# A change to a kernel

A Trainium2 kernel in raw Bass. Each change is traced through the code before it is run; then its result is given, and at the end why.

## The kernel

This version passes the check below.

~~~python
from contextlib import ExitStack
import concourse.bass as bass
from concourse import mybir
F32 = mybir.dt.float32
F32R = mybir.dt.float32r
I32 = mybir.dt.int32
ALU = mybir.AluOpType
ACT = mybir.ActivationFunctionType
AX = mybir.AxisListType
P = 128
W_SLOTS = 4
F32_CHUNKS = 1
LORA_SCALE = 32.0 / 16.0
WARM_UP = 13
MARK = 3.0e38
SBUF_FROM, SBUF_TO = 16512, 229344
B00, B10, B11, T1, T2, T4, T3 = range(7)
S1, S2, S3 = range(3)
def adaln_ffn_kernel(nc, xT, x, ids, wT, a_t, base_t, b_t, router_t, base_b, router_b, expert_map, out):
    NB, _, KC, T = xT.shape
    OC = wT.shape[1]
    D = KC * P
    NT = T // P
    ER = b_t.shape[0]
    NR = expert_map.shape[0]
    E = (NR + 1) // 2
    R = ER // E
    AR = ER + NR + 1
    KH = KC // 2
    NP = 96
    NH = (D - NP) // 2
    PL = AR + NP
    DH = D // 2
    HALF = NP // 2
    N1, PLAIN, N2 = slice(0, NH), slice(NH, NH + NP), slice(NH + NP, D)
    H1, H2 = slice(0, DH), slice(DH, D)
    AT1, AT2 = slice(0, NH), slice(HALF, DH)
    assert 2 * PL <= 512 and DH <= 512 and OC == 2 * KH and NT == 2 and NB >= 4
    ORDER = [o for j in range(KH) for o in (j, j + KH)]
    PLAIN_ORDER = [*range(KH - 1), *range(KH, KC - 1), KH - 1, KC - 1]
    PIECES = 2
    KP = KC // PIECES
    with ExitStack() as ctx:
        def sem(name):
            return ctx.enter_context(nc.semaphore(name))
        spot = [SBUF_FROM]
        def sb(name, shape, dt=F32, over=None):
            size = 4
            for n in shape[1:]:
                size *= n
            offset = spot[0] if over is None else over
            if over is None:
                spot[0] += (size + 31) // 32 * 32
                assert spot[0] <= SBUF_TO, (name, spot[0])
            return nc.alloc_sbuf_tensor_at(name, shape, dt, offset=offset)
        def split_pair(name, shape):
            hi = sb(name + "_hi", shape, F32R)
            at = spot[0]
            lo = sb(name + "_lo", shape, F32R)
            return sb(name + "_raw", shape, F32, over=at), hi, lo
        at_w = spot[0]
        w_raw, w_hi, w_lo = split_pair("w", [P, W_SLOTS, KC, P])
        s_hi = sb("s_hi", [P, 3, KH, P], F32R, over=at_w + 2 * 4 * KC * P)
        s_lo = sb("s_lo", [P, 3, KH, P], F32R, over=at_w + (W_SLOTS + 2) * 4 * KC * P)
        at_x = spot[0]
        x_split = sb("x_split", [P, KC, 2, T], F32R)
        x_raw = sb("x_raw", [P, KC, 2, T], over=at_x)
        at_pl = spot[0]
        pl_split = sb("pl_split", [P, KC, 2, PL], F32R)
        pl_hi, pl_lo = pl_split[:, :, 0, :], pl_split[:, :, 1, :]
        pl_raw = sb("pl_raw", [P, KC, 2, PL], over=at_pl)[:, :, 1, :]
        at_st = spot[0]
        st_raw, st_hi, st_lo = split_pair("st", [P, KH, 7, NH])
        hi_raw = sb("hi_raw", [P, KH, 7, NH], over=at_st)
        at_b = spot[0]
        b_split = sb("b_split", [P, 2, D], F32R)
        b_hi, b_lo = b_split[:, 0, :], b_split[:, 1, :]
        b_raw = sb("b_raw", [P, D], over=at_b + 4 * D)
        a_raw = sb("a_raw", [P, KC, ER], over=at_b)
        y_hi = sb("y_hi", [P, KC, T], F32R)
        at_y = spot[0]
        y_lo = sb("y_lo", [P, KC, T], F32R)
        y_sum = sb("y_sum", [P, KC, T], over=at_y)
        s4_tmp = sb("s4_tmp", [P, KC, T], over=at_y - 4 * KC * T)
        bias = sb("bias", [P, D])
        at_res = spot[0]
        res = sb("res", [P, NT, D])
        x0_raw = sb("x0_raw", [P, KC, T], over=at_res)
        early_raw = [sb(f"early_raw{i}", [P, KC, P], over=at_st + i * 4 * 7 * NH) for i in range(OC - W_SLOTS)]
        at_hwt = spot[0]
        hwt_hi = sb("hwt_hi", [P, NT, P], F32R)
        hwt_lo = sb("hwt_lo", [P, NT, P], F32R)
        hw = sb("hw", [P, NT, ER], over=at_hwt)
        by_expert = sb("by_expert", [P, NT, E, NR], over=at_hwt + 4 * NT * P)
        router_raw = sb("router_raw", [P, KC, NR], over=at_hwt)
        ident = sb("ident", [P, P])
        ids_sb = sb("ids_sb", [1, NB], I32)
        router_bias = sb("router_bias", [P, NR])
        at_maps = spot[0]
        map_i = sb("map_i", [P, NR], I32, over=at_maps)
        map_f = sb("map_f", [P, NR], over=at_maps + 64)
        logits = sb("logits", [P, NT, NR])
        expert_mask = sb("expert_mask", [P, E, NR])
        at_shift = spot[0]
        shift = sb("shift", [P, NT, NR])
        picked = sb("picked", [P, NT, NR], over=at_shift)
        row_max = sb("row_max", [P, NT])
        prob = sb("prob", [P, NT, NR])
        row_sum = sb("row_sum", [P, NT])
        inv_sum = sb("inv_sum", [P, NT])
        top8 = sb("top8", [P, NT, 8])
        marked = sb("marked", [P, NT, NR])
        gate = sb("gate", [P, NT, E])
        gate_n = sb("gate_n", [P, NT, E])
        ar_sum = sb("ar_sum", [P, NT, AR])
        def bank(name, shape):
            return ctx.enter_context(nc.psum_tensor(name, shape, F32))
        y_ps = bank("y_ps", [P, 2, 512])
        pl_ps = bank("pl_ps", [P, NT, 512])
        x_ps = bank("x_ps", [P, 512])
        s_ps = bank("s_ps", [P, 3, 512])
        z_ps, w_ps, v_ps = (s_ps[:, i, :] for i in range(3))
        ids_in = sem("ids_in")
        x0_in = sem("x0_in")
        w0_in = sem("w0_in")
        x_in = [sem(f"x_in{h}") for h in range(2)]
        w_in = [sem(f"w_in{s}") for s in range(W_SLOTS)]
        early_in = [sem(f"early_in{i}") for i in range(OC - W_SLOTS)]
        ar_in = sem("ar_in")
        pl_in = [sem(f"pl_in{h}") for h in range(2)]
        r00_in = sem("r00_in")
        r01_in = sem("r01_in")
        r10_in = sem("r10_in")
        r11_in = sem("r11_in")
        b_in = sem("b_in")
        small_in = sem("small_in")
        bias_in = sem("bias_in")
        res_in = [sem(f"res_in{t}") for t in range(NT)]
        stored = [sem(f"stored{t}") for t in range(NT)]
        stored_first = [sem(f"stored_first{t}") for t in range(NT)]
        x0_hi_done = sem("x0_hi_done")
        x0_lo_done = sem("x0_lo_done")
        x_hi_done = sem("x_hi_done")
        x_lo_done = sem("x_lo_done")
        w_hi_done = sem("w_hi_done")
        w_lo_done = sem("w_lo_done")
        ar_hi_done = sem("ar_hi_done")
        ar_lo_done = sem("ar_lo_done")
        pl_hi_done = sem("pl_hi_done")
        pl_lo_done = sem("pl_lo_done")
        blocks_hi_done = sem("blocks_hi_done")
        blocks_lo_done = sem("blocks_lo_done")
        t1_done = sem("t1_done")
        t2_in = sem("t2_in")
        t3_in = sem("t3_in")
        t4_in = sem("t4_in")
        t1_hi_done = sem("t1_hi_done")
        t2_hi_done = sem("t2_hi_done")
        t3_hi_done = sem("t3_hi_done")
        t4_hi_done = sem("t4_hi_done")
        t_lo_done = sem("t_lo_done")
        b_hi_done = sem("b_hi_done")
        b_lo_done = sem("b_lo_done")
        pad_done = sem("pad_done")
        ident_done = sem("ident_done")
        y_ps_done = sem("y_ps_done")
        y_part_done = sem("y_part_done")
        y_sum_done = sem("y_sum_done")
        y_hi_done = sem("y_hi_done")
        y_lo_done = sem("y_lo_done")
        s1_done = sem("s1_done")
        s_done = sem("s_done")
        s_hi_done = sem("s_hi_done")
        s_lo_done = sem("s_lo_done")
        s4_part_done = sem("s4_part_done")
        s4_done = sem("s4_done")
        s4_hi_done = sem("s4_hi_done")
        s4_lo_done = sem("s4_lo_done")
        ar_done = sem("ar_done")
        ar_part_done = sem("ar_part_done")
        ar_sum_done = sem("ar_sum_done")
        p1_done = sem("p1_done")
        p1_added = sem("p1_added")
        shifted = sem("shifted")
        exp_done = sem("exp_done")
        hw_done = sem("hw_done")
        hwt_done = sem("hwt_done")
        hwt_hi_done = sem("hwt_hi_done")
        hwt_lo_done = sem("hwt_lo_done")
        x_ps_done = sem("x_ps_done")
        z_ps_done = sem("z_ps_done")
        w_ps_done = sem("w_ps_done")
        v_ps_done = sem("v_ps_done")
        x_added = sem("x_added")
        z_added = sem("z_added")
        w_added = sem("w_added")
        v_added = sem("v_added")
        pl_part_added = sem("pl_part_added")
        pl_added = sem("pl_added")
        res_biased = sem("res_biased")
        chain_done = sem("chain_done")
        gate_done = sem("gate_done")
        mask_done = sem("mask_done")
        block = ctx.enter_context(nc.Block())
        def w_uses(b, c):
            if isinstance(b, int) and b == 0:
                return 1
            return (OC // W_SLOTS) * b + c // W_SLOTS - (1 if c % W_SLOTS == 0 else 0)
        def split(b, c):
            return OC * b + c - F32_CHUNKS + 1
        def pair(j):
            return slice(j, j + KH + 1, KH)
        def x_adds(b, i):
            return 4 * b + i - 3
        def z_adds(b, i):
            return 2 * b + i - 1
        @block.sync
        def _(sp):
            sp.dma_start(ids_sb[:, :], ids).then_inc(ids_in, 16)
            def adapter(b):
                return sp.value_load(ids_sb[0:1, bass.ds(b, 1)], min_val=0, max_val=wT.shape[0] - 1)
            def load_w(a, c):
                sp.dma_start(w_raw[:, c % W_SLOTS, :, :],
                             wT[bass.ds(a, 1), ORDER[c]].rearrange("a p k o -> (a p) k o")).then_inc(w_in[c % W_SLOTS], 16)
            def load_x(b, first=False):
                for h in range(2):
                    k = slice(h * KH, (h + 1) * KH)
                    src = xT[b, :, k, :] if first else xT[bass.ds(b, 1), :, k, :].rearrange("b p k t -> (b p) k t")
                    sp.dma_start(x_raw[:, k, 1, :], src).then_inc(x_in[h], 16)
            def load_plain(h):
                k = slice(h * KH, (h + 1) * KH)
                sp.dma_start(pl_raw[:, k, AR:PL], base_t[:, k, PLAIN]).then_inc(pl_in[h], 16)
            def load_block(dst, half, cols, landed):
                sp.dma_start(dst, base_t[:, half * KH:(half + 1) * KH, cols]).then_inc(landed, 16)
            def load_res(b, t, first=False):
                if not first:
                    if isinstance(b, int) and b == 1:
                        sp.wait_ge(stored_first[t], 16)
                    else:
                        sp.wait_ge(stored[t], 16 * (b - 1))
                sp.dma_start(res[:, t, :], x[b, t * P:(t + 1) * P, :] if first else
                             x[bass.ds(b, 1), t * P:(t + 1) * P, :].rearrange("b p d -> (b p) d")).then_inc(res_in[t], 16)
            def store(b, t, cols):
                dst = out[b, t * P:(t + 1) * P, cols] if isinstance(b, int) else \
                    out[bass.ds(b, 1), t * P:(t + 1) * P, cols].rearrange("b p d -> (b p) d")
                sp.dma_start(dst, res[:, t, cols]).then_inc(stored[t], 16)
            def store_element(b, last=False):
                sp.wait_ge(z_added, z_adds(b, 2))
                store(b, 0, slice(0, D))
                if last:
                    sp.wait_ge(v_added, b + 1)
                    store(b, 1, H2)
                sp.wait_ge(x_added, x_adds(b, 4))
                store(b, 1, H1 if last else slice(0, D))
            def stage1_loads(b, this, nxt, last=False):
                for c in range(OC):
                    if c + W_SLOTS < OC or (not last and c < W_SLOTS + 2):
                        sp.wait_ge(y_ps_done, OC * b + c + 1)
                        load_w(this if c + W_SLOTS < OC else nxt, (c + W_SLOTS) % OC)
                    if c in (3, 4):
                        load_res(b, c - 3)
            def stage2_moves(b, nxt):
                sp.wait_ge(y_ps_done, OC * b + OC)
                load_x(b + 1)
                sp.wait_ge(w_ps_done, b + 1)
                for c in (2, 3):
                    load_w(nxt, c)
                store_element(b)
            sp.wait_ge(ids_in, 16)
            id0 = adapter(0)
            sp.dma_start(w_raw[:, 0, :, :], wT[bass.ds(id0, 1), 0].rearrange("a p k o -> (a p) k o")).then_inc(w0_in, 16)
            for c in range(1, W_SLOTS):
                load_w(id0, c)
            for i in range(OC - W_SLOTS):
                sp.dma_start(early_raw[i][:, :, :], wT[bass.ds(id0, 1), ORDER[W_SLOTS + i]].rearrange("a p k o -> (a p) k o")).then_inc(early_in[i], 16)
            sp.dma_start(a_raw[:, :, :], a_t).then_inc(ar_in, 16)
            sp.dma_start(router_raw[:, :, :], router_t).then_inc(ar_in, 16)
            for h in range(2):
                load_plain(h)
            load_block(hi_raw[:, :, T4, :], 0, N1, r00_in)
            load_block(hi_raw[:, :, T3, :], 0, N2, r01_in)
            load_block(st_raw[:, :, T4, :], 1, N1, r10_in)
            load_block(st_raw[:, :, T3, :], 1, N2, r11_in)
            for src, dst in ((expert_map, map_i), (router_b, router_bias)):
                sp.dma_start(dst[:, :], src.rearrange("(a n) -> a n", a=1).to_broadcast([P, src.shape[0]])).then_inc(small_in, 16)
            sp.dma_start(b_raw[:, :], b_t).then_inc(b_in, 16)
            sp.dma_start(bias[:, :], base_b.rearrange("(a n) -> a n", a=1).to_broadcast([P, D])).then_inc(bias_in, 16)
            sp.wait_ge(y_ps_done, F32_CHUNKS)
            sp.wait_ge(x0_lo_done, PIECES)
            for t in range(NT):
                load_res(0, t, first=True)
            id1 = adapter(1)
            for c in range(W_SLOTS):
                sp.wait_ge(y_ps_done, W_SLOTS + c + 1)
                load_w(id1, c)
            load_x(1, first=True)
            id2 = adapter(2)
            stage1_loads(1, id1, id2)
            with sp.Fori(1, NB - 2) as b:
                nxt, after = adapter(b + 1), adapter(b + 2)
                stage2_moves(b, nxt)
                stage1_loads(b + 1, nxt, after)
            final = adapter(NB - 1)
            stage2_moves(NB - 2, final)
            stage1_loads(NB - 1, final, None, last=True)
            store_element(NB - 1, last=True)
            sp.wait_ge(stored[0], 16 * (NB - 1))
            sp.wait_ge(stored[1], 16 * NB)
        @block.scalar
        def _(act):
            def evacuate(b, c):
                act.wait_ge(y_ps_done, OC * b + c + 1)
                nc.scalar.copy(y_sum[:, ORDER[c], :], y_ps[:, c % 2, T:2 * T]).then_inc(y_part_done, 1)
            def make_y_hi(b, j):
                act.wait_ge(y_sum_done, OC * b + 2 * j + 2)
                nc.scalar.copy(y_hi[:, pair(j), :], y_sum[:, pair(j), :]).then_inc(y_hi_done, 1)
            def adapter_hi(b, c):
                act.wait_ge(w_in[c % W_SLOTS], 16 * w_uses(b, c))
                nc.scalar.copy(w_hi[:, c % W_SLOTS, :, :], w_raw[:, c % W_SLOTS, :, :]).then_inc(w_hi_done, 1)
            def early_hi(c):
                act.wait_ge(early_in[c - W_SLOTS], 16)
                if c - W_SLOTS >= F32_CHUNKS:
                    act.wait_ge(y_ps_done, c - W_SLOTS + 1)
                nc.scalar.copy(w_hi[:, c % W_SLOTS, :, :], early_raw[c - W_SLOTS][:, :, :]).then_inc(w_hi_done, 1)
            def sums_hi(b):
                act.wait_ge(s_done, KH * b)
                nc.scalar.copy(s_hi[:, :, :, :], s_ps[:, :, :].rearrange("p s (j t) -> p s j t", t=P)).then_inc(s_hi_done, 1)
            def ar_part(b):
                act.wait_ge(ar_done, 2 * b + 2)
                nc.scalar.copy(ar_sum[:, :, :], pl_ps[:, :, PL:PL + AR]).then_inc(ar_part_done, 1)
            def make_x_hi(b):
                for h in range(2):
                    k = slice(h * KH, (h + 1) * KH)
                    act.wait_ge(x_in[h], 16 * b)
                    nc.scalar.copy(x_split[:, k, 0, :], x_raw[:, k, 1, :]).then_inc(x_hi_done, 1)
            def fourth_hi(b):
                act.wait_ge(s4_done, b)
                nc.scalar.copy(y_hi[:, 0:KH, P:T], y_sum[:, 0:KH, P:T]).then_inc(s4_hi_done, 1)
            def exponential(b):
                act.wait_ge(shifted, b + 1)
                nc.scalar.activation(prob[:, :, :], shift[:, :, :], ACT.Exp).then_inc(exp_done, 1)
            def make_hwt_hi(b):
                act.wait_ge(hwt_done, b + 1)
                nc.scalar.copy(hwt_hi[:, :, :], v_ps[:, 0:T].rearrange("p (t n) -> p t n", n=P)).then_inc(hwt_hi_done, 1)
            def ar_hi():
                act.wait_ge(ar_in, 32)
                nc.scalar.copy(pl_hi[:, :, 0:ER], a_raw[:, :, :]).then_inc(ar_hi_done, 1)
                nc.scalar.copy(pl_hi[:, :, ER:ER + NR], router_raw[:, :, :]).then_inc(ar_hi_done, 1)
            def plain_hi(h):
                k = slice(h * KH, (h + 1) * KH)
                act.wait_ge(pl_in[h], 16)
                nc.scalar.copy(pl_hi[:, k, AR:PL], pl_raw[:, k, AR:PL]).then_inc(pl_hi_done, 1)
            def block_hi(block_of, src):
                nc.scalar.copy(st_hi[:, :, block_of, :], src).then_inc(blocks_hi_done, 1)
            def element(b, last=False):
                for c in range(OC):
                    if not last or c + 2 < OC:
                        adapter_hi(b, c + 2)
                    evacuate(b, c)
                    if c % 2:
                        make_y_hi(b, c // 2)
                    if isinstance(b, int) and b == 1 and c == 6:
                        act.wait_ge(t4_in, 16)
                        nc.scalar.copy(st_hi[:, :, T4, :], st_raw[:, :, T4, :]).then_inc(t4_hi_done, 1)
                sums_hi(b)
                if isinstance(b, int) and b == 1:
                    act.wait_ge(t3_in, 16)
                    nc.scalar.copy(st_hi[:, :, T3, :], st_raw[:, :, T3, :]).then_inc(t3_hi_done, 1)
                ar_part(b)
                exponential(b)
                if not last:
                    make_x_hi(b + 1)
                make_hwt_hi(b)
                fourth_hi(b)
            act.dma_start(x0_raw[:, :, :], xT[0]).then_inc(x0_in, 16)
            for j in range(PIECES):
                k = slice(j * KP, (j + 1) * KP)
                act.wait_ge(x0_in, 16)
                nc.scalar.copy(x_split[:, k, 0, :], x0_raw[:, k, :]).then_inc(x0_hi_done, 1)
            for c in range(F32_CHUNKS, W_SLOTS):
                adapter_hi(0, c)
            for c in range(W_SLOTS, W_SLOTS + F32_CHUNKS):
                early_hi(c)
            for c in range(OC):
                if c >= F32_CHUNKS:
                    evacuate(0, c)
                if c % 2:
                    make_y_hi(0, c // 2)
                if F32_CHUNKS <= c < OC - W_SLOTS:
                    early_hi(c + W_SLOTS)
                if c == 4:
                    ar_hi()
                if c in (5, 6):
                    plain_hi(c - 5)
                if c == 6:
                    act.wait_ge(r00_in, 16)
                    act.wait_ge(w_lo_done, split(0, OC - 1))
                    block_hi(B00, hi_raw[:, :, T4, :])
            act.wait_ge(r10_in, 16)
            block_hi(B10, st_raw[:, :, T4, :])
            ar_part(0)
            act.wait_ge(t1_done, 1)
            nc.scalar.copy(st_hi[:, :, T1, :], st_raw[:, :, T2, :]).then_inc(t1_hi_done, 1)
            act.wait_ge(r11_in, 16)
            block_hi(B11, st_raw[:, :, T3, :])
            exponential(0)
            act.wait_ge(b_in, 16)
            act.wait_ge(ar_lo_done, 2)
            nc.scalar.copy(b_hi[:, :], b_raw[:, :]).then_inc(b_hi_done, 1)
            make_x_hi(1)
            make_hwt_hi(0)
            for c in (OC, OC + 1):
                adapter_hi(0, c)
            act.wait_ge(t2_in, 16)
            nc.scalar.copy(st_hi[:, :, T2, :], st_raw[:, :, T2, :]).then_inc(t2_hi_done, 1)
            element(1)
            with act.Fori(2, NB - 1) as b:
                element(b)
            element(NB - 1, last=True)
        @block.vector
        def _(dve):
            def adapter_lo(b, c):
                s = c % W_SLOTS
                dve.wait_ge(w_hi_done, split(b, c))
                nc.vector.tensor_tensor(w_lo[:, s, :, :], w_raw[:, s, :, :], w_hi[:, s, :, :], ALU.subtract).then_inc(w_lo_done, 1)
            def early_lo(c):
                dve.wait_ge(w_hi_done, split(0, c))
                dve.wait_ge(y_ps_done, c - W_SLOTS + 1)
                nc.vector.tensor_tensor(w_lo[:, c % W_SLOTS, :, :], early_raw[c - W_SLOTS][:, :, :], w_hi[:, c % W_SLOTS, :, :],
                                        ALU.subtract).then_inc(w_lo_done, 1)
            def make_x_lo(b):
                for h in range(2):
                    k = slice(h * KH, (h + 1) * KH)
                    dve.wait_ge(x_hi_done, 2 * (b - 1) + h + 1)
                    nc.vector.tensor_tensor(x_split[:, k, 1, :], x_raw[:, k, 1, :], x_split[:, k, 0, :],
                                            ALU.subtract).then_inc(x_lo_done, 1)
            def make_y_sum(b, c):
                dve.wait_ge(y_part_done, split(b, c))
                o = ORDER[c]
                nc.vector.tensor_tensor(y_sum[:, o, :], y_ps[:, c % 2, 0:T], y_sum[:, o, :], ALU.add).then_inc(y_sum_done, 1)
            def make_y_lo(b, j):
                dve.wait_ge(y_hi_done, KH * b + j + 1)
                nc.vector.tensor_tensor(y_lo[:, pair(j), :], y_sum[:, pair(j), :], y_hi[:, pair(j), :],
                                        ALU.subtract).then_inc(y_lo_done, 1)
            def sums(b, j):
                y00, y10, y11 = y_sum[:, j, 0:P], y_sum[:, j, P:T], y_sum[:, j + KH, P:T]
                s1, s2, s3 = (s_ps[:, i, j * P:(j + 1) * P] for i in (S1, S2, S3))
                dve.wait_ge(y_sum_done, OC * b + 2 * j + 2)
                nc.vector.tensor_tensor(s1, y10, y11, ALU.subtract).then_inc(s1_done, 1)
                nc.vector.tensor_tensor(s3, y00, y10, ALU.subtract)
                dve.wait_ge(s1_done, KH * (b - 1) + j + 1)
                nc.vector.tensor_tensor(s2, s1, y00, ALU.subtract).then_inc(s_done, 1)
            def sums_lo(b):
                dve.wait_ge(s_hi_done, b)
                nc.vector.tensor_tensor(s_lo[:, :, :, :], s_ps[:, :, :].rearrange("p s (j t) -> p s j t", t=P), s_hi[:, :, :, :],
                                        ALU.subtract).then_inc(s_lo_done, 1)
            def fourth(b):
                dve.wait_ge(ar_done, 2 * b + 1)
                dve.wait_ge(s_lo_done, b)
                nc.vector.tensor_tensor(y_sum[:, 0:KH, P:T], y_hi[:, KH:KC, 0:P], s_hi[:, S2, :, :], ALU.add).then_inc(s4_part_done, 1)
                nc.vector.tensor_tensor(s4_tmp[:, 0:KH, P:T], y_lo[:, KH:KC, 0:P], s_lo[:, S2, :, :], ALU.add).then_inc(s4_part_done, 1)
                dve.wait_ge(s4_part_done, 2 * b)
                nc.vector.tensor_tensor(y_sum[:, 0:KH, P:T], y_sum[:, 0:KH, P:T], s4_tmp[:, 0:KH, P:T], ALU.add).then_inc(s4_done, 1)
            def fourth_lo(b):
                dve.wait_ge(s4_hi_done, b)
                nc.vector.tensor_tensor(y_lo[:, 0:KH, P:T], y_sum[:, 0:KH, P:T], y_hi[:, 0:KH, P:T], ALU.subtract).then_inc(s4_lo_done, 1)
            def per_tile(ap, n):
                return ap.rearrange("p (t n) -> p t n", t=1).to_broadcast([P, NT, n])
            def routing_logits(b):
                at = 11 * b
                if isinstance(b, int) and b == 0:
                    dve.wait_ge(mask_done, 1 + E)
                    dve.wait_ge(small_in, 32)
                dve.wait_ge(ar_part_done, b + 1)
                nc.vector.tensor_tensor(ar_sum[:, :, :], pl_ps[:, :, 0:AR], ar_sum[:, :, :], ALU.add).then_inc(ar_sum_done, 1)
                dve.wait_ge(ar_sum_done, b + 1)
                nc.vector.tensor_tensor(logits[:, :, :], ar_sum[:, :, ER:ER + NR], per_tile(router_bias[:, :], NR),
                                        ALU.add).then_inc(chain_done, 1)
                dve.wait_ge(chain_done, at + 1)
                nc.vector.tensor_reduce(row_max[:, :], logits[:, :, :], AX.X, ALU.max).then_inc(chain_done, 1)
                for t in range(NT):
                    nc.vector.max(top8[:, t, :], logits[:, t, :]).then_inc(chain_done, 1)
                dve.wait_ge(chain_done, at + 4)
                nc.vector.tensor_tensor(shift[:, :, :], logits[:, :, :],
                                        row_max[:, :].rearrange("p (t n) -> p t n", n=1).to_broadcast([P, NT, NR]),
                                        ALU.subtract).then_inc(shifted, 1)
                for t in range(NT):
                    nc.vector.match_replace(marked[:, t, :], top8[:, t, :], logits[:, t, :], MARK).then_inc(chain_done, 1)
            def routing_gates(b):
                at = 11 * b
                dve.wait_ge(exp_done, b + 1)
                nc.vector.tensor_reduce(row_sum[:, :], prob[:, :, :], AX.X, ALU.add).then_inc(chain_done, 1)
                dve.wait_ge(chain_done, at + 6)
                for t in range(NT):
                    nc.vector.scalar_tensor_tensor(out=picked[:, t, :], in0=marked[:, t, :], scalar=row_max[:, t:t + 1],
                                                   in1=prob[:, t, :], op0=ALU.is_gt, op1=ALU.mult).then_inc(chain_done, 1)
                dve.wait_ge(chain_done, at + 9)
                nc.vector.tensor_tensor(by_expert[:, :, :, :],
                                        picked[:, :, :].rearrange("p t (e n) -> p t e n", e=1).to_broadcast([P, NT, E, NR]),
                                        expert_mask[:, :, :].rearrange("p (t e) n -> p t e n", t=1).to_broadcast([P, NT, E, NR]),
                                        ALU.mult).then_inc(chain_done, 1)
                nc.vector.reciprocal(inv_sum[:, :], row_sum[:, :]).then_inc(chain_done, 1)
                dve.wait_ge(chain_done, at + 10)
                nc.vector.tensor_reduce(gate[:, :, :], by_expert[:, :, :, :], AX.X, ALU.add).then_inc(gate_done, 1)
                dve.wait_ge(gate_done, 2 * b + 1)
                dve.wait_ge(chain_done, at + 11)
                nc.vector.scalar_tensor_tensor(out=gate_n[:, :, :], in0=gate[:, :, :], scalar=LORA_SCALE,
                                               in1=inv_sum[:, :].rearrange("p (t n) -> p t n", n=1).to_broadcast([P, NT, E]),
                                               op0=ALU.mult, op1=ALU.mult).then_inc(gate_done, 1)
                dve.wait_ge(gate_done, 2 * b + 2)
                nc.vector.tensor_tensor(hw[:, :, :].rearrange("p t (e r) -> p t e r", e=E),
                                        ar_sum[:, :, 0:ER].rearrange("p t (e r) -> p t e r", e=E),
                                        gate_n[:, :, :].rearrange("p t (e r) -> p t e r", r=1).to_broadcast([P, NT, E, R]),
                                        ALU.mult).then_inc(hw_done, 1)
            def make_hwt_lo(b):
                dve.wait_ge(hwt_hi_done, b + 1)
                nc.vector.tensor_tensor(hwt_lo[:, :, :], v_ps[:, 0:T].rearrange("p (t n) -> p t n", n=P), hwt_hi[:, :, :],
                                        ALU.subtract).then_inc(hwt_lo_done, 1)
            def add_bias(b, t):
                dve.wait_ge(res_in[t], 16 * (b + 1))
                nc.vector.tensor_tensor(res[:, t, :], res[:, t, :], bias[:, :], ALU.add).then_inc(res_biased, 1)
            def add(t, cols, ps):
                return nc.vector.tensor_tensor(res[:, t, cols], ps, res[:, t, cols], ALU.add)
            def take(t, cols, ps):
                return nc.vector.tensor_tensor(res[:, t, cols], res[:, t, cols], ps, ALU.subtract)
            def add_plain(b):
                dve.wait_ge(ar_done, 2 * b + 2)
                nc.vector.tensor_tensor(res[:, :, PLAIN], pl_ps[:, :, AR:PL], res[:, :, PLAIN], ALU.add).then_inc(pl_part_added, 1)
                dve.wait_ge(pl_part_added, b + 1)
                nc.vector.tensor_tensor(res[:, :, PLAIN], pl_ps[:, :, PL + AR:2 * PL], res[:, :, PLAIN], ALU.add).then_inc(pl_added, 1)
            def stage2(b, last):
                second = isinstance(b, int) and b == 1
                dve.wait_ge(res_biased, 2 * b + 2)
                dve.wait_ge(x_ps_done, x_adds(b, 1))
                add(0, N1, x_ps[:, AT1]).then_inc(x_added, 1)
                routing_gates(b)
                dve.wait_ge(z_ps_done, z_adds(b, 1))
                add(1, N2, z_ps[:, AT2]).then_inc(z_added, 1)
                if second:
                    t3_lo()
                else:
                    fourth(b)
                dve.wait_ge(x_ps_done, x_adds(b, 2))
                take(0, N2, x_ps[:, AT1]).then_inc(x_added, 1)
                make_hwt_lo(b)
                if second:
                    fourth(b)
                fourth_lo(b)
                if not last and not second:
                    make_x_lo(b + 1)
                dve.wait_ge(x_ps_done, x_adds(b, 3))
                dve.wait_ge(z_added, z_adds(b, 1))
                take(1, N2, x_ps[:, AT1]).then_inc(x_added, 1)
                if second:
                    t4_lo()
                    make_x_lo(b + 1)
                add_plain(b)
                dve.wait_ge(pl_added, b + 1)
                dve.wait_ge(w_ps_done, b + 1)
                dve.wait_ge(x_added, x_adds(b, 1))
                add(0, H1, w_ps[:, 0:DH]).then_inc(w_added, 1)
                dve.wait_ge(z_ps_done, z_adds(b, 2))
                dve.wait_ge(x_added, x_adds(b, 2))
                add(0, H2, z_ps[:, 0:DH]).then_inc(z_added, 1)
                dve.wait_ge(v_ps_done, b + 1)
                dve.wait_ge(x_added, x_adds(b, 3))
                add(1, H2, v_ps[:, 0:DH]).then_inc(v_added, 1)
                dve.wait_ge(x_ps_done, x_adds(b, 4))
                add(1, H1, x_ps[:, 0:DH]).then_inc(x_added, 1)
            def ar_lo():
                dve.wait_ge(ar_hi_done, 2)
                nc.vector.tensor_tensor(pl_lo[:, :, 0:ER], a_raw[:, :, :], pl_hi[:, :, 0:ER], ALU.subtract).then_inc(ar_lo_done, 1)
                nc.vector.tensor_tensor(pl_lo[:, :, ER:ER + NR], router_raw[:, :, :], pl_hi[:, :, ER:ER + NR],
                                        ALU.subtract).then_inc(ar_lo_done, 1)
            def plain_lo(h):
                k = slice(h * KH, (h + 1) * KH)
                dve.wait_ge(pl_hi_done, h + 1)
                nc.vector.tensor_tensor(pl_lo[:, k, AR:PL], pl_raw[:, k, AR:PL], pl_hi[:, k, AR:PL], ALU.subtract).then_inc(pl_lo_done, 1)
            def block_lo(n, block_of, src):
                dve.wait_ge(blocks_hi_done, n)
                nc.vector.tensor_tensor(st_lo[:, :, block_of, :], src, st_hi[:, :, block_of, :], ALU.subtract).then_inc(blocks_lo_done, 1)
            r00, r01 = hi_raw[:, :, T4, :], hi_raw[:, :, T3, :]
            r10, r11 = st_raw[:, :, T4, :], st_raw[:, :, T3, :]
            r_t1 = st_raw[:, :, T2, :]
            def block_sum_1():
                dve.wait_ge(r00_in, 16)
                dve.wait_ge(r01_in, 16)
                nc.vector.tensor_tensor(r_t1, r01, r00, ALU.add).then_inc(t1_done, 1)
            def t1_lo():
                dve.wait_ge(t1_hi_done, 1)
                nc.vector.tensor_tensor(st_lo[:, :, T1, :], r_t1, st_hi[:, :, T1, :], ALU.subtract).then_inc(t_lo_done, 1)
            def t2_lo():
                dve.wait_ge(t2_hi_done, 1)
                dve.wait_ge(t4_in, 16)
                nc.vector.tensor_tensor(st_lo[:, :, T2, :], st_raw[:, :, T2, :], st_hi[:, :, T2, :], ALU.subtract).then_inc(t_lo_done, 1)
            def t3_lo():
                dve.wait_ge(t3_hi_done, 1)
                nc.vector.tensor_tensor(st_lo[:, :, T3, :], st_raw[:, :, T3, :], st_hi[:, :, T3, :], ALU.subtract).then_inc(t_lo_done, 1)
            def t4_lo():
                dve.wait_ge(t4_hi_done, 1)
                nc.vector.tensor_tensor(st_lo[:, :, T4, :], st_raw[:, :, T4, :], st_hi[:, :, T4, :], ALU.subtract).then_inc(t_lo_done, 1)
            def element(b, last=False):
                second = isinstance(b, int) and b == 1
                dve.wait_ge(z_added, z_adds(b, 0))
                dve.wait_ge(w_added, b)
                dve.wait_ge(v_added, b)
                for c in range(OC):
                    if not last or c + 2 < OC:
                        adapter_lo(b, c + 2)
                    make_y_sum(b, c)
                    if c % 2:
                        sums(b, c // 2)
                        dve.wait_ge(s_done, KH * (b - 1) + c // 2 + 1)
                        make_y_lo(b, c // 2)
                    if second and c == 0:
                        t2_lo()
                    if c == 6:
                        add_bias(b, 0)
                add_bias(b, 1)
                sums_lo(b)
                routing_logits(b)
                stage2(b, last)
            for j in range(PIECES):
                k = slice(j * KP, (j + 1) * KP)
                dve.wait_ge(x0_hi_done, j + 1)
                nc.vector.tensor_tensor(x_split[:, k, 1, :], x0_raw[:, k, :], x_split[:, k, 0, :], ALU.subtract).then_inc(x0_lo_done, 1)
            for c in range(F32_CHUNKS, W_SLOTS):
                adapter_lo(0, c)
            for c in range(OC):
                if c < F32_CHUNKS:
                    dve.wait_ge(y_ps_done, c + 1)
                    nc.vector.tensor_copy(y_sum[:, ORDER[c], :], y_ps[:, c, 0:T]).then_inc(y_sum_done, 1)
                else:
                    make_y_sum(0, c)
                if c % 2:
                    make_y_lo(0, c // 2)
                if c < OC - W_SLOTS:
                    early_lo(c + W_SLOTS)
                if c == 4:
                    ar_lo()
                if c in (5, 6):
                    plain_lo(c - 5)
            block_lo(1, B00, r00)
            block_sum_1()
            block_lo(2, B10, r10)
            dve.wait_ge(res_in[0], 16)
            dve.wait_ge(p1_done, 1)
            take(0, N2, w_ps[:, AT1]).then_inc(p1_added, 1)
            routing_logits(0)
            dve.wait_ge(res_in[1], 16)
            dve.wait_ge(p1_done, 2)
            take(1, N2, x_ps[:, AT1]).then_inc(p1_added, 1)
            t1_lo()
            routing_gates(0)
            block_lo(3, B11, r11)
            dve.wait_ge(b_hi_done, 1)
            nc.vector.tensor_tensor(b_lo[:, :], b_raw[:, :], b_hi[:, :], ALU.subtract).then_inc(b_lo_done, 1)
            dve.wait_ge(bias_in, 16)
            dve.wait_ge(p1_added, 2)
            add_bias(0, 0)
            make_hwt_lo(0)
            add_bias(0, 1)
            make_x_lo(1)
            for c in (OC, OC + 1):
                adapter_lo(0, c)
            dve.wait_ge(res_biased, 2)
            add_plain(0)
            dve.wait_ge(pl_added, 1)
            dve.wait_ge(w_ps_done, 1)
            add(0, H1, w_ps[:, 0:DH]).then_inc(w_added, 1)
            dve.wait_ge(z_ps_done, 1)
            add(0, H2, z_ps[:, 0:DH]).then_inc(z_added, 1)
            dve.wait_ge(x_ps_done, 1)
            add(1, H1, x_ps[:, 0:DH]).then_inc(x_added, 1)
            dve.wait_ge(v_ps_done, 1)
            add(1, H2, v_ps[:, 0:DH]).then_inc(v_added, 1)
            element(1)
            with dve.Fori(2, NB - 1) as b:
                element(b)
            element(NB - 1, last=True)
        @block.tensor
        def _(pe):
            def stage1_chunk(b, c):
                s = c % W_SLOTS
                pe.wait_ge(w_lo_done, split(b, c))
                pe.wait_ge(y_sum_done, OC * b + c - 1)
                for k in range(KC):
                    nc.tensor.matmul(y_ps[:, c % 2, :], w_hi[:, s, k, :], x_split[:, k, :, :].rearrange("p s t -> p (s t)"),
                                     start=(k == 0), stop=False)
                    mm = nc.tensor.matmul(y_ps[:, c % 2, 0:T], w_lo[:, s, k, :], x_split[:, k, 0, :], start=False, stop=(k == KC - 1))
                mm.then_inc(y_ps_done, 1)
            def stage1_float32(c):
                if c > 0:
                    pe.wait_ge(w_in[c], 16)
                for k in range(KC):
                    if c == 0 and k == 0:
                        pe.wait_ge(w0_in, 16)
                    if c == 0 and k == 0:
                        pe.wait_ge(x0_in, 16)
                    mm = nc.tensor.matmul(y_ps[:, c, 0:T], w_raw[:, c, k, :], x0_raw[:, k, :], start=(k == 0), stop=(k == KC - 1))
                mm.then_inc(y_ps_done, 1)
            def plain(b, first=False):
                for t, part in ((1, 0), (0, 0), (1, 1), (0, 1)):
                    for k in PLAIN_ORDER[:KC - 2] if part == 0 else PLAIN_ORDER[KC - 2:]:
                        if first and t == 1 and k in (0, KH):
                            pe.wait_ge(pl_lo_done, k // KH + 1)
                        if t == 1 and k < KH:
                            pe.wait_ge(y_lo_done, KH * b + k + 1)
                        hi, lo = (y[:, k, t * P:(t + 1) * P] for y in (y_hi, y_lo))
                        nc.tensor.matmul(pl_ps[:, t, 0:2 * PL], hi, pl_split[:, k, :, :].rearrange("p s n -> p (s n)"), start=(k == 0), stop=False)
                        mm = nc.tensor.matmul(pl_ps[:, t, 0:PL], lo, pl_split[:, k, 0, :], start=False, stop=(k == KC - 1))
                    if part:
                        mm.then_inc(ar_done, 1)
            def product(ps, y_block, block_of, begins=True, at=AT1):
                dst = ps[:, at]
                hi, lo = y_block
                for j in range(KH):
                    nc.tensor.matmul(dst, hi(j), st_hi[:, j, block_of, :], start=begins and j == 0, stop=False, skip_group_check=not begins)
                    nc.tensor.matmul(dst, hi(j), st_lo[:, j, block_of, :], start=False, stop=False, skip_group_check=not begins)
                    mm = nc.tensor.matmul(dst, lo(j), st_hi[:, j, block_of, :], start=False, stop=(j == KH - 1),
                                          skip_group_check=not begins)
                return mm
            def y_block(half, t):
                return [(lambda j, y=y: y[:, half * KH + j, t * P:(t + 1) * P]) for y in (y_hi, y_lo)]
            def s_block(i):
                return [(lambda j, s=s: s[:, i, j, :]) for s in (s_hi, s_lo)]
            def lora_b(t, ps, cols, begins=False):
                dst = ps[:, 0:DH]
                skip = not begins
                nc.tensor.matmul(dst, hwt_hi[:, t, :], b_hi[:, cols], start=begins, stop=False, skip_group_check=skip)
                nc.tensor.matmul(dst, hwt_hi[:, t, :], b_lo[:, cols], start=False, stop=False, skip_group_check=skip)
                return nc.tensor.matmul(dst, hwt_lo[:, t, :], b_hi[:, cols], start=False, stop=True, skip_group_check=skip)
            def transposes():
                for t in range(NT):
                    mm = nc.tensor.matmul(v_ps[:, t * P:(t + 1) * P], hw[:, t, :], ident[:, :], is_transpose=True,
                                          start=(t == 0), stop=True, skip_group_check=True)
                mm.then_inc(hwt_done, 1)
            def first_stage2():
                pe.wait_ge(pad_done, 2)
                pe.wait_ge(ar_lo_done, 2)
                plain(0, first=True)
                pe.wait_ge(blocks_lo_done, 1)
                product(w_ps, y_block(0, 0), B00).then_inc(p1_done, 1)
                product(x_ps, y_block(0, 1), B00).then_inc(p1_done, 1)
                pe.wait_ge(blocks_lo_done, 2)
                pe.wait_ge(p1_added, 1)
                product(w_ps, y_block(1, 0), B10, begins=False)
                pe.wait_ge(p1_added, 2)
                product(x_ps, y_block(1, 1), B10, begins=False)
                pe.wait_ge(t_lo_done, 1)
                product(z_ps, y_block(0, 0), T1, at=AT2)
                pe.wait_ge(hw_done, 1)
                transposes()
                pe.wait_ge(blocks_lo_done, 3)
                product(z_ps, y_block(1, 0), B11, begins=False, at=AT2)
                pe.wait_ge(b_lo_done, 1)
                pe.wait_ge(hwt_lo_done, 1)
                lora_b(0, w_ps, H1).then_inc(w_ps_done, 1)
                lora_b(0, z_ps, H2).then_inc(z_ps_done, 1)
                lora_b(1, x_ps, H1).then_inc(x_ps_done, 1)
                product(v_ps, y_block(0, 1), T1, at=AT2)
                product(v_ps, y_block(1, 1), B11, begins=False, at=AT2)
                lora_b(1, v_ps, H2).then_inc(v_ps_done, 1)
            def stage2(b):
                pe.wait_ge(pl_added, b)
                plain(b)
                pe.wait_ge(x_added, x_adds(b, 0))
                product(x_ps, y_block(0, 0), B00).then_inc(x_ps_done, 1)
                pe.wait_ge(s_lo_done, b)
                pe.wait_ge(z_added, z_adds(b, 0))
                product(z_ps, s_block(S1), T1, at=AT2).then_inc(z_ps_done, 1)
                pe.wait_ge(t_lo_done, 2)
                pe.wait_ge(x_added, x_adds(b, 1))
                product(x_ps, s_block(S2), T2, begins=False).then_inc(x_ps_done, 1)
                pe.wait_ge(hw_done, b + 1)
                pe.wait_ge(v_added, b)
                transposes()
                pe.wait_ge(w_added, b)
                product(w_ps, y_block(1, 0), B10)
                pe.wait_ge(t_lo_done, 3)
                pe.wait_ge(x_added, x_adds(b, 2))
                product(x_ps, s_block(S3), T3, begins=False).then_inc(x_ps_done, 1)
                pe.wait_ge(z_added, z_adds(b, 1))
                pe.wait_ge(s4_lo_done, b)
                product(z_ps, y_block(0, 1), B11, begins=False, at=AT2)
                pe.wait_ge(hwt_lo_done, b + 1)
                lora_b(0, w_ps, H1).then_inc(w_ps_done, 1)
                lora_b(0, z_ps, H2).then_inc(z_ps_done, 1)
                lora_b(1, v_ps, H2, begins=True).then_inc(v_ps_done, 1)
                pe.wait_ge(t_lo_done, 4)
                pe.wait_ge(x_added, x_adds(b, 3))
                product(x_ps, y_block(1, 1), T4, begins=False)
                lora_b(1, x_ps, H1).then_inc(x_ps_done, 1)
            def element(b):
                pe.wait_ge(x_lo_done, 2 * b)
                for c in range(OC):
                    stage1_chunk(b, c)
                stage2(b)
            pe.wait_ge(ident_done, 2)
            for i in range(WARM_UP):
                nc.tensor.matmul(v_ps[:, 0:P], ident[:, :], ident[:, :], start=True, stop=True)
            for c in range(F32_CHUNKS):
                stage1_float32(c)
            pe.wait_ge(x0_lo_done, PIECES)
            for c in range(F32_CHUNKS, OC):
                stage1_chunk(0, c)
            first_stage2()
            with pe.Fori(1, NB - 1) as b:
                element(b)
            element(NB - 1)
        @block.gpsimd
        def _(pool):
            nc.gpsimd.memset(ident[:, :], 0.0).then_inc(ident_done, 1)
            pool.wait_ge(ident_done, 1)
            nc.gpsimd.affine_select(out=ident[:, :], in_=ident[:, :], compare_op=ALU.not_equal, fill=1.0, base=0,
                                    pattern=[[-1, P]], channel_multiplier=1).then_inc(ident_done, 1)
            nc.gpsimd.memset(pl_hi[:, :, AR - 1:AR].bitcast(F32), 0.0).then_inc(pad_done, 1)
            nc.gpsimd.memset(pl_lo[:, :, AR - 1:AR].bitcast(F32), 0.0).then_inc(pad_done, 1)
            def add_block(dst, src, landed):
                pool.dma_start(dst, src, accum_op=ALU.add).then_inc(landed, 16)
            pool.wait_ge(small_in, 32)
            nc.gpsimd.tensor_copy(map_f[:, :], map_i[:, :]).then_inc(mask_done, 1)
            pool.wait_ge(mask_done, 1)
            for e in range(E):
                nc.gpsimd.tensor_scalar(expert_mask[:, e, :], map_f[:, :], float(e), None, ALU.is_equal).then_inc(mask_done, 1)
            pool.wait_ge(t_lo_done, 1)
            add_block(st_raw[:, :, T2, :], base_t[:, KH:KC, N2], t2_in)
            pool.wait_ge(blocks_lo_done, 3)
            add_block(st_raw[:, :, T3, :], base_t[:, 0:KH, N2], t3_in)
            pool.wait_ge(t2_in, 16)
            add_block(st_raw[:, :, T4, :], st_raw[:, :, T2, :], t4_in)
            pool.wait_ge(z_added, 1)
            pool.dma_start(out[0, 0:P, :], res[:, 0, :]).then_inc(stored_first[0], 16)
            pool.wait_ge(v_added, 1)
            pool.dma_start(out[0, P:T, :], res[:, 1, :]).then_inc(stored_first[1], 16)
def kernel(x, itok_B_3_7, L0_cond_weight, L0_ffn_base_W, L0_ffn_base_b, L0_ffn_router_W, L0_ffn_router_b,
           L0_ffn_A, L0_ffn_B, L0_ffn_expert_map):
    import numpy as np
    import concourse.bacc as bacc
    from concourse.bass_utils import run_bass_kernel_spmd
    nc = bacc.Bacc("TRN2", target_bir_lowering=False, num_devices=1)
    NB, T, D = x.shape
    NA = L0_cond_weight.shape[0]
    E, R, _ = L0_ffn_A.shape
    NR = L0_ffn_router_W.shape[0]
    KC = D // P
    x, cond, base, a, bm, router = (np.asarray(v) for v in (x, L0_cond_weight, L0_ffn_base_W, L0_ffn_A, L0_ffn_B, L0_ffn_router_W))
    arrays = {
        "xT": x.reshape(NB, T, KC, P).transpose(0, 3, 2, 1),
        "x": x,
        "ids": np.asarray(itok_B_3_7).reshape(1, NB),
        "wT": cond.reshape(NA, KC, P, KC, P).transpose(0, 1, 4, 3, 2),
        "a_t": a.reshape(E * R, KC, P).transpose(2, 1, 0),
        "base_t": base.reshape(D, KC, P).transpose(2, 1, 0),
        "b_t": bm.transpose(0, 2, 1).reshape(E * R, D),
        "router_t": router.reshape(NR, KC, P).transpose(2, 1, 0),
        "base_b": np.asarray(L0_ffn_base_b),
        "router_b": np.asarray(L0_ffn_router_b),
        "expert_map": np.asarray(L0_ffn_expert_map),
    }
    arrays = {name: np.ascontiguousarray(v) for name, v in arrays.items()}
    args = [nc.dram_tensor(f"in_{name}", v.shape, mybir.dt.from_np(v.dtype), kind="ExternalInput").ap() for name, v in arrays.items()]
    args.append(nc.dram_tensor("out", (NB, T, D), F32, kind="ExternalOutput").ap())
    adaln_ffn_kernel(nc, *args)
    result = run_bass_kernel_spmd(nc, [{f"in_{name}": v for name, v in arrays.items()}], core_ids=[0])
    return result.results[0]["out"]
~~~

## The check

Each version is built for the chip and then run in the instruction-level simulator with its race detector on. The run must end, and the outputs must be finite and agree with the reference within bounds. A version can fail by a data race, a semaphore race, a deadlock, NaN or inf, wrong values, a read of memory that it has not written, or a refusal by the build. The simulator fills memory that was never written with NaN and refuses most reads of bytes that still belong to an earlier tile.

## Change 1, to the kernel above

~~~diff
--- before.py
+++ after.py
@@ -34,6 +34,7 @@
     HALF = NP // 2
     N1, PLAIN, N2 = slice(0, NH), slice(NH, NH + NP), slice(NH + NP, D)
     H1, H2 = slice(0, DH), slice(DH, D)
+    CUT1, CUT2 = slice(0, P), slice(P, DH)
     AT1, AT2 = slice(0, NH), slice(HALF, DH)
     assert 2 * PL <= 512 and DH <= 512 and OC == 2 * KH and NT == 2 and NB >= 4
     ORDER = [o for j in range(KH) for o in (j, j + KH)]
@@ -250,8 +251,11 @@
                 if last:
                     sp.wait_ge(v_added, b + 1)
                     store(b, 1, H2)
-                sp.wait_ge(x_added, x_adds(b, 4))
-                store(b, 1, H1 if last else slice(0, D))
+                    sp.wait_ge(x_added, x_adds(b, 5))
+                    store(b, 1, CUT1)
+                else:
+                    sp.wait_ge(x_added, x_adds(b, 4))
+                    store(b, 1, slice(0, D))
             def stage1_loads(b, this, nxt, last=False):
                 for c in range(OC):
                     if c + W_SLOTS < OC or (not last and c < W_SLOTS + 2):
@@ -417,6 +421,8 @@
             with act.Fori(2, NB - 1) as b:
                 element(b)
             element(NB - 1, last=True)
+            act.wait_ge(x_added, x_adds(NB - 1, 4))
+            act.dma_start(out[NB - 1, P:T, CUT2], res[:, 1, CUT2]).then_inc(stored[1], 16)
         @block.vector
         def _(dve):
             def adapter_lo(b, c):
@@ -567,6 +573,10 @@
                 add(1, H2, v_ps[:, 0:DH]).then_inc(v_added, 1)
                 dve.wait_ge(x_ps_done, x_adds(b, 4))
                 add(1, H1, x_ps[:, 0:DH]).then_inc(x_added, 1)
+                if last:
+                    dve.wait_ge(w_ps_done, b + 2)
+                    dve.wait_ge(x_added, x_adds(b, 4))
+                    add(1, CUT1, w_ps[:, CUT1]).then_inc(x_added, 1)
             def ar_lo():
                 dve.wait_ge(ar_hi_done, 2)
                 nc.vector.tensor_tensor(pl_lo[:, :, 0:ER], a_raw[:, :, :], pl_hi[:, :, 0:ER], ALU.subtract).then_inc(ar_lo_done, 1)
@@ -725,7 +735,7 @@
             def s_block(i):
                 return [(lambda j, s=s: s[:, i, j, :]) for s in (s_hi, s_lo)]
             def lora_b(t, ps, cols, begins=False):
-                dst = ps[:, 0:DH]
+                dst = ps[:, cols if cols in (CUT1, CUT2) else H1]
                 skip = not begins
                 nc.tensor.matmul(dst, hwt_hi[:, t, :], b_hi[:, cols], start=begins, stop=False, skip_group_check=skip)
                 nc.tensor.matmul(dst, hwt_hi[:, t, :], b_lo[:, cols], start=False, stop=False, skip_group_check=skip)
@@ -761,7 +771,7 @@
                 product(v_ps, y_block(0, 1), T1, at=AT2)
                 product(v_ps, y_block(1, 1), B11, begins=False, at=AT2)
                 lora_b(1, v_ps, H2).then_inc(v_ps_done, 1)
-            def stage2(b):
+            def stage2(b, last=False):
                 pe.wait_ge(pl_added, b)
                 plain(b)
                 pe.wait_ge(x_added, x_adds(b, 0))
@@ -789,13 +799,20 @@
                 lora_b(1, v_ps, H2, begins=True).then_inc(v_ps_done, 1)
                 pe.wait_ge(t_lo_done, 4)
                 pe.wait_ge(x_added, x_adds(b, 3))
-                product(x_ps, y_block(1, 1), T4, begins=False)
-                lora_b(1, x_ps, H1).then_inc(x_ps_done, 1)
-            def element(b):
+                if last:
+                    lora_b(1, x_ps, CUT2)
+                mm = product(x_ps, y_block(1, 1), T4, begins=False)
+                if last:
+                    mm.then_inc(x_ps_done, 1)
+                    pe.wait_ge(w_added, b + 1)
+                    lora_b(1, w_ps, CUT1, begins=True).then_inc(w_ps_done, 1)
+                else:
+                    lora_b(1, x_ps, H1).then_inc(x_ps_done, 1)
+            def element(b, last=False):
                 pe.wait_ge(x_lo_done, 2 * b)
                 for c in range(OC):
                     stage1_chunk(b, c)
-                stage2(b)
+                stage2(b, last)
             pe.wait_ge(ident_done, 2)
             for i in range(WARM_UP):
                 nc.tensor.matmul(v_ps[:, 0:P], ident[:, :], ident[:, :], start=True, stop=True)
@@ -807,7 +824,7 @@
             first_stage2()
             with pe.Fori(1, NB - 1) as b:
                 element(b)
-            element(NB - 1)
+            element(NB - 1, last=True)
         @block.gpsimd
         def _(pool):
             nc.gpsimd.memset(ident[:, :], 0.0).then_inc(ident_done, 1)
~~~

### Trace

1. Hunks in order.
 - New constants `CUT1 = slice(0, P)` and `CUT2 = slice(P, DH)`.
 - `store_element(last)`: the H1 store of token tile 1 becomes a CUT1 store after `x_adds(b, 5)`. Semaphores `x_added` and `stored[1]`.
 - Scalar queue: a new DMA of `res[:, 1, CUT2]` to `out`, incrementing `stored[1]` by 16.
 - Vector: one extra add from `w_ps[:, CUT1]` into `res[:, 1, CUT1]`, with waits on `w_ps_done` and `x_added`.
 - `lora_b`: the destination columns depend on `cols`.
 - Tensor `stage2(b, last)`: lora CUT2 into `x_ps` before product T4, lora CUT1 into `w_ps` afterwards, and `element(NB - 1, last=True)`.

2. Sizes. The exact D is not printed. The assert gives DH at most 512. With KC = 8 as a worked case, D = 1024, DH = 512, NH = 464, AT1 = 0:464, AT2 = 48:512, CUT1 = 0:128, CUT2 = 128:512. The two cuts tile H1 exactly.

3. Do older `lora_b` calls change? `cols if cols in (CUT1, CUT2) else H1` compares slices by value. H1 = 0:512 and H2 = 512:1024 match neither cut, so both select `ps[:, 0:512]`, as before. CUT1 gives 128 destination columns against `b_hi[:, 0:128]`, and CUT2 gives 384 against 384. Shapes and B columns agree.

4. Does the lora in front of T4 damage `x_ps`? In the last element, `product(x_ps, y_block(0, 0), B00)` starts the bank. The Trainium skill's PSUM page says such a start clears the written bits of the whole 2 KiB bank on the quadrants written, so columns 464:512 are clear and 0:464 are set. S2 and S3 accumulate onto 0:464. Lora CUT2 then adds on 128:464, and its first matmul overwrites 464:512 while the next two add there. T4 adds on 0:464. The final bank is T4's total on 0:128 and total plus lora on 128:512. Every column that `add(1, H1, x_ps[:, 0:DH])` reads has been written in this group. The reorder needs `hwt_lo_done` and `b_lo_done`; the first is waited on earlier in the same `stage2` and the second in `first_stage2`. The overwrite hazard with the vector read of stage 3 is covered by `pe.wait_ge(x_added, x_adds(b, 3))`, which stands before the new call.

5. Counts on `x_ps_done`: element 0 gives 1 and each later element gives 4. In the last element B00, S2, S3 and now `mm.then_inc(x_ps_done, 1)` on T4 still give 4. The final value is 4(NB-1)+1 = `x_adds(NB-1, 4)`, and the vector wait is met only after T4 and the earlier CUT2 lora. Matmuls complete in program order.

6. Reuse of `w_ps`. `pe.wait_ge(w_added, b + 1)`: `w_added` rises once per element, so b+1 is reached by this element's `add(0, H1, w_ps[:, 0:DH])`. That is the last reader of the bank. The new group then starts with `begins=True`, clearing bits of bank w alone; z and v are other banks of `s_ps`. The former group there closed with the stop of `product(w_ps, y_block(1, 0), B10)` over 0:464, so no group is left open. The three matmuls form hi·hi, hi·lo, lo·hi over 0:128, which is the missing lora part.

7. Can this wait lock? The vector add into w needs `pl_added`, `w_ps_done >= b+1` and `x_added >= x_adds(b,1)`, none of which needs tensor work behind the new wait. No cycle.

8. Counts on `w_ps_done`: after element b it is b+1, and the extra increment makes it b+2 = NB+1. `dve.wait_ge(w_ps_done, b + 2)` needs exactly this one. The sync queue's waits on it end at NB-1. Closed.

9. The vector add on CUT1 reads and rewrites `res[:, 1, 0:128]` after `x_adds(b, 4)`, which the preceding H1 add signals. That orders the same-engine read after write. It raises `x_added` to 4b+2, and `x_adds(b, 5)` = 4b+5-3 = 4b+2. The sync CUT1 store therefore sees the finished columns.

10. The scalar DMA waits for `x_adds(NB - 1, 4)`, so the H1 add is complete. It reads columns 128:512 while the vector engine may write 0:128: disjoint. The plain part of columns 464:560 was added earlier, by `pl_added`. The three final DRAM destinations are H2, CUT1 and CUT2, also disjoint. A DMA from the scalar queue is legal, and partition counts match at 128. No data race on bytes.

11. What happens on `stored[1]`? Before the change: element 0 uses `stored_first[1]`, elements 1 to NB-2 give one store each (NB-2), and the last gives H2 and H1 (2). The total is NB stores, and `sp.wait_ge(stored[1], 16 * NB)` is the full count. With NB = 4 that is 64.

12. After the change the last element gives H2, CUT1 and CUT2: NB-2+3 = NB+1 stores. With NB = 4 the total is 80. No hunk touches the final `sp.wait_ge(stored[1], 16 * NB)`, which still asks for 64.

13. Do earlier waits order the last three? `load_res(NB-1, 1)` waits for 16(NB-2), so 32 is settled for NB = 4. From 32, the three stores add 48 in total, and the wait needs 32 of them. H2 and CUT2 can meet it while CUT1 is in flight; H2 and CUT1 can meet it while CUT2 is in flight; parts of all three can as well. CUT2 comes from another queue, and the sync queue waits nowhere on its completion. The Trainium skill's DMA page states that completion is not in issue order and that DMAs sharing one semaphore can fill each other's counts, so an intermediate value does not tell what landed.

14. Is another wait left to cover it? The scalar queue ends with its `dma_start`, and the gpsimd queue ends with its own stores. Nothing waits for 16(NB+1). The last 16 increments are thus not ordered with the kernel's end, and the final wait can be met by different sets of increments.

15. Weighing. Arithmetic, PSUM bits, banks, `w_ps_done`, `x_added` and the tensor/vector handshake close. The one fault is the final count: three unordered stores on one semaphore against a wait one store short. Values would most likely still be right when the simulator drains its DMAs, so the forecast is a semaphore race reported on `stored[1]`. The remaining doubt is whether the detector objects to a closing wait with no dependent access behind it.

Verdict before the run: it fails with a semaphore race (chance of passing: 22 in 100).

### Result

The version failed with a semaphore race.

~~~text
SemaphoreRace: SP (I-2364) waits for semaphore $126 stored1 >= 128, which can be met by SP (I-458) (incremented it to 112), Activation (I-746) (incremented it to 128) and also by Activation (I-746) (incremented it to 128), SP (I-460) (incremented it to 144): on hardware the wait may pass after either.
~~~

## Why change 1 failed

Another version passed the same check. Against the failing version:

~~~diff
--- before.py
+++ after.py
@@ -138,6 +138,7 @@
         bias_in = sem("bias_in")
         res_in = [sem(f"res_in{t}") for t in range(NT)]
         stored = [sem(f"stored{t}") for t in range(NT)]
+        stored_last = sem("stored_last")
         stored_first = [sem(f"stored_first{t}") for t in range(NT)]
         x0_hi_done = sem("x0_hi_done")
         x0_lo_done = sem("x0_lo_done")
@@ -309,6 +310,7 @@
             stage1_loads(NB - 1, final, None, last=True)
             store_element(NB - 1, last=True)
             sp.wait_ge(stored[0], 16 * (NB - 1))
+            sp.wait_ge(stored_last, 16)
             sp.wait_ge(stored[1], 16 * NB)
         @block.scalar
         def _(act):
@@ -422,7 +424,7 @@
                 element(b)
             element(NB - 1, last=True)
             act.wait_ge(x_added, x_adds(NB - 1, 4))
-            act.dma_start(out[NB - 1, P:T, CUT2], res[:, 1, CUT2]).then_inc(stored[1], 16)
+            act.dma_start(out[NB - 1, P:T, CUT2], res[:, 1, CUT2]).then_inc(stored_last, 16)
         @block.vector
         def _(dve):
             def adapter_lo(b, c):
~~~

The message gives the final wait as `stored[1]` >= 128, so `sp.wait_ge(stored[1], 16 * NB)` has NB = 8. Elements 1 to 6 bring the semaphore to 96. The last element now has three stores on it: H2 from sync, CUT2 through `act.dma_start(...).then_inc(stored[1], 16)`, and CUT1 from sync. They bring it from 96 to 144, while the wait still asks for 128.

The message names both ways: the sync store to 112 and then the Activation store to 128, or the Activation store to 128 and then the other sync store to 144. No wait orders the Activation increment against the second sync store.

The rule comes from the message: different increments can meet the wait. The Trainium skill's DMA page agrees that completion is not FIFO per issuing engine and that DMAs in flight on one semaphore fill each other's count.

The repair moves CUT2 to `stored_last` and adds `sp.wait_ge(stored_last, 16)`. `stored[1]` again totals 16 * 8 = 128 and its wait needs every store. This is a cure. In the original kernel only two last stores shared the semaphore, and the wait took the full count.

On a chip the wait could pass with one store's data not landed. Whether the output is then read too early is not settled, since no page says whether the end of a kernel drains open DMAs (not run).

The trace in hindsight. The forecast was right. Steps 11 to 13 decided it: NB stores before, NB+1 after, the closing wait unchanged, and the CUT2 store on another queue that nothing orders with CUT1. The worked case NB = 4 gave 80 against 64; the real run has NB = 8, hence 144 against 128, the same shortfall of 16.

One sentence of step 4 is loose: on columns 464:512 the final bank holds the lora part alone, since T4 and the other products write only 0:464.

The result settles the doubt of step 15, whether the checker objects to a closing wait that no access follows: it does. Step 15's remark that values would likely still be right is a guess that no run shows. D = 1024 in step 2 is assumed, as the step says. The pass of the other version, which keeps the split of columns, agrees with steps 4 to 9 in the simulator.

To carry over. When a store is split or moved to another queue, recount every increment on its completion semaphore against the final wait. If the wait is below the full total and nothing orders the last stores, different stores can meet it; give the added store its own semaphore and wait.
